# A change to a kernel

A Trainium2 kernel in raw Bass. Each change is traced through the code before it is run; then its result is given, and at the end why.

## The inputs

The reference program's inputs, by name, type and shape:

~~~text
x: float32 [64, 64, 128]
ctx_1024: float32 [64, 64, 128]
g_xattn: float32 [1]
g_ffn: float32 [1]
L0_xattn_ln1_g: float32 [128]
L0_xattn_ln1_b: float32 [128]
L0_xattn_ln2_g: float32 [128]
L0_xattn_ln2_b: float32 [128]
L0_xattn_Wq: float32 [128, 128]
L0_xattn_Wk: float32 [128, 128]
L0_xattn_Wv: float32 [128, 128]
L0_xattn_Wfc: float32 [128, 128]
L0_ffn_Wg: float32 [128, 8]
L0_ffn_Ws1: float32 [128, 256]
L0_ffn_Ws3: float32 [128, 256]
L0_ffn_Ws2: float32 [256, 128]
L0_ffn_We1: float32 [8, 128, 256]
L0_ffn_We3: float32 [8, 128, 256]
L0_ffn_We2: float32 [8, 256, 128]
~~~

## The kernel

This version passes the check below. Parts that the changes do not touch are left out, as marked.

~~~python
from contextlib import ExitStack
import concourse.bass as bass
from concourse import mybir
ALU = mybir.AluOpType
ACT = mybir.ActivationFunctionType
AX_X = mybir.AxisListType.X
F32 = mybir.dt.float32
F32R = mybir.dt.float32r
I32 = mybir.dt.int32
P = 128
EPS = 1e-5
def gated_attention_and_experts(nc, x, ctx_in, g_xattn, g_ffn, ln1_g, ln1_b, ln2_g, ln2_b,
                                wq, wk, wv, wfc, wg, ws1, ws3, ws2, we1, we3, we2, out, w_dram):
    B, L, D = x.shape
    E, _, F = we1.shape
    HEADS = 16
    HD = D // HEADS
    SCALE = float(HD) ** -0.5
    NT = B * L // P
    HG = HEADS // 2
    CG = HG * HD
    NE = E + 1
    FH = F // P
    CH = 4
    NC = NT // CH
    CT = CH * P
    UP = 2 * F
    EW = UP + FH * D
    WALL = NE * EW
    WSL = 2 * P
    SPLITS = WALL // WSL
    WS_FROM = NT - 1 - SPLITS
    T = B * L
    ROWS = CT
    SLOTS = (2 * T + E * (ROWS - 1)) // ROWS
    JMAX = T // ROWS
    DYN = SLOTS - E
    XROWS = (E - 1) * T + (DYN + 1) * ROWS
    XW = D + 2
    NOWHERE = 1000.0
    ZROWS = 8
    YROWS = 2 * T + SLOTS * ROWS
    XALL = -(-XROWS // (P * ZROWS)) * P * ZROWS
    WBUF = 3
    RING = 6
    XBUF = 4
    SHARED = NC
    BEFORE = 6
    UNITS = SHARED + SLOTS
    GROUPS = [(0, 8), (8, 16), (16, 24), (24, 28), (28, 32)]
    NG = len(GROUPS)
    VW = 2 * HD + 2
    NHP = HEADS // 2
    assert B % 2 == 0 and L == 64 and D == P and WALL % WSL == 0 and 0 < WS_FROM < 6 and T % ROWS == 0 and NT == 32
    xt = x.rearrange("(t b) l d -> (b l) t d", b=2)
    ct = ctx_in.rearrange("(t b) l d -> (b l) t d", b=2)
    ot = out.rearrange("(t b) l d -> (b l) t d", b=2)
    xs = nc.dram_tensor("expert_rows", (XALL, XW), F32).ap()
    ys = nc.dram_tensor("token_sums", (YROWS, D), F32).ap()
    with ExitStack() as stack:
        def sb(name, shape, dt=F32):
            return stack.enter_context(nc.sbuf_tensor(name, shape, dt))
        def sem(name):
            return stack.enter_context(nc.semaphore(name))
# ... lines 65 to 79 left out
        gate3 = sb("gate3", [P, 1])
        ident = sb("ident", [P, P])
        head_ab = sb("head_ab", [P, 2, HG])
        head_mask = sb("head_mask", [P, HG])
# ... lines 84 to 86 left out
        var_x = sb("var_x", [P, 1])
        var_b_eps = sb("var_b_eps", [P, 2])
        rstd_b = sb("rstd_b", [P, 2, 2])
        scale_in = sb("scale_in", [P, 2, 2])
        minus_half = sb("minus_half", [P, 2])
        eps = sb("eps", [P, 2])
        norm = sb("norm", [P, 2, 2, D])
        sT = sb("sT", [P, 2, D])
        tT = sb("tT", [P, 2, D])
        k_st = sb("k_st", [P, 2, 2, L])
        k_mask = sb("k_mask", [P, 2, 2, HG, L])
        qT = sb("qT", [P, 2, P])
        v_mov = sb("v_mov", [P, 2, NHP, 2, VW])
        row_max = sb("row_max", [P, 2, HEADS])
        prob = sb("prob", [P, 2, HEADS, L])
        probT = sb("probT", [P, 2, NHP, P])
        inv_sum = sb("inv_sum", [P, NHP, 2])
        attn = sb("attn", [P, 2, D])
        attnT = sb("attnT", [P, 2, D])
        stats2 = sb("stats2", [P, 6])
        mv2 = sb("mv2", [P, 2, 2])
        xT_f32 = sb("xT_f32", [P, 2, D])
        order = sb("order", [P, E])
        top1 = sb("top1", [P, NT])
        top2 = sb("top2", [P, NT])
        rank = sb("rank", [P, NT])
        share = sb("share", [P, NT])
        GT = max(z - a for a, z in GROUPS)
        gate_tmp = sb("gate_tmp", [P, 5, GT * E])
        chosen = sb("chosen", [P, E * GT])
# ... lines 117 to 126 left out
        earlier = sb("earlier", [P, E, E])
# ... lines 128 to 146 left out
        yrows = prob[:, :, :, :].rearrange("p b h k -> p (b h k)")[:, FH * CT:2 * FH * CT].rearrange("p (m q) -> p m q", m=2)
        act_g = probT[:, :, :, :].rearrange("p b h q -> p (b h q)")[:, 0:FH * CT].rearrange("p (f q) -> p f q", f=FH)
        yT = k_mask[:, :, :, :, :].rearrange("p b s h k -> p (b s h k)")[:, 0:2 * CT].rearrange("p (m q) -> p m q", m=2)
        xrows = c_sb[:, 0:XBUF * CH, :].rearrange("p (m k) d -> p m k d", m=XBUF)
# ... lines 151 to 153 left out
        h_lo = sb("h_lo", [P, 2, FH, CT], F32R)
        def by_tile(v):
            return v.rearrange("p (t e) -> p t e", e=E)
        ps = stack.enter_context(nc.psum_tensor("ps", [P, 8, 512], F32))
        p_in = ps[:, 0, 0:2 * D].rearrange("p (a d) -> p a d", a=2)
        p_x2 = ps[:, 0, 2 * D:3 * D]
        p_x2_turn = ps[:, 6, 0:D]
        p_x2_late = ps[:, 7, 0:D]
        p_q = ps[:, 1, 0:P]
        p_v = ps[:, 1, 256:256 + 2 * CG].rearrange("p (a h d) -> p a h d", a=2, d=HD)
        p_s = ps[:, 2:4, :].rearrange("p g (h k) -> p (g h) k", k=L)
        p_pT = ps[:, 4:6, :]
        p_o = ps[:, 6, 0:NHP * 2 * VW].rearrange("p (h b v) -> p h b v", h=NHP, b=2)
        p_out = ps[:, 7, 0:D]
        p_k = ps[:, 7, D:D + P]
        p_rank = ps[:, 7, 2 * D:2 * D + P]
        p_totals = ps[:, 7, 2 * D + 64:2 * D + 64 + E]
        p_logit = ps[:, 7, 2 * D:2 * D + NT * E].rearrange("p (t e) -> p t e", e=E)
        x_in = [sem(f"x_in{i}") for i in range(4)]
        c_in = [sem(f"c_in{i}") for i in range(4)]
        w_in = sem("w_in")
        small_in = sem("small_in")
        w_slice_in = [sem(f"w_slice_in{i}") for i in range(RING)]
        out_done = sem("out_done")
        ident_zero = sem("ident_zero")
        consts_ready = sem("consts_ready")
        mask_step = sem("mask_step")
        mask_ready = sem("mask_ready")
        v_static = sem("v_static")
        gate_ready = sem("gate_ready")
        stats_done = sem("stats_done")
# ... lines 185 to 194 left out
        k_out = sem("k_out")
        q_out = sem("q_out")
        v_out = sem("v_out")
        k_masked = sem("k_masked")
        s_ready = sem("s_ready")
        max_done = sem("max_done")
        s_shifted = sem("s_shifted")
        exp_done = sem("exp_done")
        prob_turned = sem("prob_turned")
        probT_done = sem("probT_done")
        o_ready = sem("o_ready")
        inv_done = sem("inv_done")
        attn_ready = sem("attn_ready")
        attn_turned = sem("attn_turned")
        attnT_ready = sem("attnT_ready")
        fc_ready = sem("fc_ready")
        x2_ready = sem("x2_ready")
        stats2_done = sem("stats2_done")
        aggr2_done = sem("aggr2_done")
        xT_f32_ready = sem("xT_f32_ready")
        xn2_ready = sem("xn2_ready")
        xn2_turned = sem("xn2_turned")
        xT_lo_ready = sem("xT_lo_ready")
        w_hi_ready = sem("w_hi_ready")
        w_split = sem("w_split")
        logits_ready = sem("logits_ready")
        gate_exp = sem("gate_exp")
# ... lines 222 to 233 left out
        ranked = sem("ranked")
# ... lines 235 to 255 left out
        FIRST, LAST = -3, NT + 5
        def attention_steps(step, first, unit):
            for t in range(FIRST, LAST + 1):
                step(t, t % 2)
                if t == NT:
                    first()
                if NT < t < LAST:
                    unit(t - NT - 1)
        EARLY = LAST - NT - 1
        def expert_units(unit):
            for n in range(EARLY, UNITS):
                unit(n)
        def within(i):
            return not isinstance(i, int) or 0 <= i < NT
        def reused(i, n=2):
            return not isinstance(i, int) or i >= n
        def up_bank(f, which):
            return 2 * (1 - f) + which
        def slot_of(n):
            return n - BEFORE if BEFORE <= n < BEFORE + SLOTS else None
        def chunk_of(n):
            return n if n < BEFORE else n - SLOTS
        def w_of(n, low):
            s = slot_of(n)
            if s is not None and s >= E:
                return (wbuf_lo if low else wbuf_hi)[:, (s - E) % WBUF, :]
            e = E if s is None else s
            return (w_lo if low else w_hi)[:, e * EW:(e + 1) * EW]
        def w_up(n, low, which, f):
            at = which * F + f * P
            return w_of(n, low)[:, at:at + P]
        def w_down(n, low, f):
            at = UP + f * D
            return w_of(n, low)[:, at:at + D]
        def x_chunk(n):
            return chunk_of(n) if slot_of(n) is None else slot_of(n) % 2
        def xT_tile(t, i):
            flat = t[:, :, :].rearrange("p c t -> p (c t)")
            return flat[:, i * P:(i + 1) * P] if isinstance(i, int) else flat[:, bass.ts(i, P)]
        def splits(t):
            return not isinstance(t, int) or WS_FROM <= t < WS_FROM + SPLITS
        def w_slice(t):
            t = t - WS_FROM
            return slice(t * WSL, (t + 1) * WSL) if isinstance(t, int) else bass.ts(t, WSL)
        GATE_STEP = [14, 22, 30, 34, None]
        COUNT_STEP = [16, 24, 32, 36, None]
        RANK_STEP = [17, 25, 33, 37, None]
        TAIL_UNIT = 4
        TURN_FROM = 1
        def turned_in(n):
            if n == BEFORE - 1:
                return [BEFORE, BEFORE + 1]
            return [n + 2] if n >= BEFORE and slot_of(n + 2) is not None else []
        def scatter_tiles(t):
            if 18 <= t < NT:
                return range(t - 18, t - 17)
            return {NT: [14], NT + 1: [15], NT + 2: [16, 17], NT + 3: [18, 19], NT + 4: [20, 21],
                    NT + 5: [22, 23]}.get(t, [])
        def x2_bank(t):
            return p_x2 if t <= NT else p_x2_turn if t == NT + 1 else p_x2_late
        IN_FROM = [0, 4, 8, 20]
# ... lines 317 to 325 left out
            def load_slice(j):
                if j >= RING:
                    sp.wait_ge(w_split, j - RING + 1)
                e, part = divmod(j, 3)
                if part < 2:
                    src = ((we1, we3)[part][e] if e < E else (ws1, ws3)[part])
                    to = w_raw[:, j % RING, :]
                else:
                    src = (we2[e] if e < E else ws2).rearrange("(h f) d -> f h d", f=P)
                    to = w_raw[:, j % RING, :].rearrange("p (h d) -> p h d", h=FH)
                sp.dma_start(to, src).then_inc(w_slice_in[j % RING], 16)
            def clear_rows(n):
                sp.dma_start(blocks[n], zeros[:, :]).then_inc(rows_zero, 16)
# ... lines 339 to 346 left out
            def load_rows(s):
                at = s * T if s < E else sp.value_load(slot_row[0:1, s - E:s - E + 1], min_val=0, max_val=XROWS - ROWS)
                if s >= XBUF:
                    sp.wait_ge(rows_lo, s - XBUF + 1)
                rows = xs[at:at + ROWS, :] if s < E else xs[bass.ds(at, ROWS), :]
                sp.dma_start(xrows[:, s % XBUF, :, :].rearrange("p k d -> p (k d)"),
                             rows.rearrange("(p r) d -> p (r d)", p=P)).then_inc(xrows_in[s % XBUF], 16)
            def load_weights(s):
                b = (s - E) % WBUF
                e = sp.value_load(slot_w[0:1, s - E:s - E + 1], min_val=0, max_val=(E - 1) * EW)
                if s - E >= WBUF:
                    sp.wait_ge(y_ready, BEFORE + s - WBUF + 1)
                for to, of in ((wbuf_hi, w_hi), (wbuf_lo, w_lo)):
                    sp.dma_start(to[:, b, :].bitcast(F32), of[:, bass.ds(e, EW)].bitcast(F32)).then_inc(wbuf_in[b], 16)
# ... lines 361 to 386 left out
        def _(pool):
            pool.memset(ident[:, :], 0.0).then_inc(ident_zero, 1)
            pool.memset(head_ab[:, :, :], 1.0).then_inc(mask_step, 1)
            pool.wait_ge(ident_zero, 1)
# ... lines 391 to 393 left out
            pool.affine_select(out=head_ab[:, :, :], in_=head_ab[:, :, :], compare_op=ALU.is_ge, fill=0.0, base=0,
                               pattern=[[-CG, 2], [-HD, HG]], channel_multiplier=1).then_inc(mask_step, 1)
            pool.wait_ge(mask_step, 2)
            pool.affine_select(out=head_ab[:, :, :], in_=head_ab[:, :, :], compare_op=ALU.is_ge, fill=0.0,
                               base=HD - 1, pattern=[[CG, 2], [HD, HG]], channel_multiplier=-1).then_inc(mask_step, 1)
            pool.wait_ge(mask_step, 3)
            pool.tensor_tensor(head_mask[:, :], head_ab[:, 0, :], head_ab[:, 1, :], ALU.add).then_inc(mask_ready, 1)
            pool.wait_ge(mask_ready, 1)
            pool.iota(order[:, :], [[-1, E]], base=E, channel_multiplier=0,
                      allow_small_or_imprecise_dtypes=True).then_inc(consts_ready, 1)
            pool.memset(minus_half[:, :], -0.5)
            pool.memset(eps[:, :], EPS).then_inc(scale_step, 1)
            pool.wait_ge(scale_step, 1)
            SC = 6
            def tables():
# ... lines 409 to 411 left out
                pool.iota(c_sb[:, :, D].rearrange("p (c k) -> p c k", k=CH), [[CT, NC], [1, CH]], base=0,
                          channel_multiplier=CH, allow_small_or_imprecise_dtypes=True).then_inc(table_step, 1)
                pool.wait_ge(table_step, 1)
                pool.tensor_scalar(c_sb[:, :, D], c_sb[:, :, D], 1.0 / T, None, ALU.mult)
# ... lines 416 to 435 left out
            def scatter(i):
                pool.wait_ge(pos_ready, 1 + [i < z for _, z in GROUPS].index(True))
                if i == 0:
                    pool.wait_ge(rows_zero, 16 * (XALL // (P * ZROWS)))
                for k in range(2):
                    pool.indirect_dma_start(out=xs, out_offset=bass.IndirectOffsetOnAxis(pos[:, k, i:i + 1], 0),
                                            in_=c_sb[:, i, :], in_offset=None).then_inc(scattered, 16)
            def variance_late(i, b):
                pool.wait_ge(aggr2_done, i + 1)
                pool.tensor_tensor(var_b_eps[:, 1:2], mv2[:, b, 1:2], eps[:, 0:1], ALU.add).then_inc(var2_done, 1)
                pool.wait_ge(var2_done, i + 1)
            def scale_late(i, b):
                pool.wait_ge(xn2_ready, i - 1)
                pool.tensor_tensor(rstd_b[:, b, 1:2], var_b_eps[:, 1:2], minus_half[:, 1:2],
                                   ALU.pow).then_inc(tail_step, 1)
                pool.wait_ge(tail_step, i - (NT - 6) + 1)
            def step(t, b):
# ... lines 453 to 455 left out
                if within(i):
# ... lines 457 to 465 left out
                    pool.wait_ge(scale_step, at + 2)
                    pool.tensor_tensor(var_x[:, :], mv[:, b, 1, 1:2], one, ALU.mult).then_inc(scale_step, 1)
                    pool.wait_ge(scale_step, at + 3)
                    pool.tensor_tensor(var_x[:, :], var_x[:, :], one, ALU.mult).then_inc(scale_step, 1)
                    pool.wait_ge(scale_step, at + 4)
                    pool.tensor_tensor(var_b_eps[:, 0:1], var_x[:, :], eps[:, 0:1], ALU.add).then_inc(scale_step, 1)
                if within(i2) and not (isinstance(t, int) and t > NT):
                    variance_late(i2, b)
                if within(i):
# ... lines 475 to 480 left out
                    pool.wait_ge(scale_step, at + 6)
                    pool.tensor_tensor(one, rstd_b[:, b, 0:1], one, ALU.mult).then_inc(scale_ready, 1)
                    pool.wait_ge(scale_ready, i + 1)
                elif within(i2) and t <= NT:
                    scale_late(i2, b)
                i = t + 1
                if within(i):
# ... lines 488 to 491 left out
                    pool.tensor_tensor(k_mask[:, m, :, :, :],
                                       k_st[:, m, :, :].unsqueeze(2).broadcast_to(shape),
                                       head_mask[:, :].unsqueeze(1).unsqueeze(3).broadcast_to(shape),
                                       ALU.mult).then_inc(k_masked, 1)
                i = t - 5
                if within(i):
# ... lines 498 to 513 left out
            def scatter_sums(n):
                s = slot_of(n)
                pool.wait_ge(y_taken, n + 1)
                for k in range(CH):
                    pool.indirect_dma_start(out=ys, out_offset=bass.IndirectOffsetOnAxis(y_at[:, s, k:k + 1], 0),
                                            in_=yrows[:, s % 2, k * D:(k + 1) * D], in_offset=None).then_inc(
                                                ys_stored[s % 2], 16)
            def unit(n):
                if n == TAIL_UNIT:
                    for i in range(24, 28):
                        scatter(i)
                if n == TAIL_UNIT + 1:
                    for i in range(28, 32):
                        scatter(i)
                if n >= TURN_FROM and slot_of(n - 1) is not None:
                    scatter_sums(n - 1)
# ... lines 530 to 532 left out
        def _(act):
# ... lines 534 to 542 left out
            def gate_exponentials(g):
                t0, t1 = GROUPS[g]
                if g > 0:
                    act.wait_ge(pos_ready, g)
                act.wait_ge(logits_ready, t1)
                act.activation(by_tile(gate_tmp[:, 0, 0:(t1 - t0) * E]), p_logit[:, t0:t1, :], ACT.Exp,
                               scale=-1.0).then_inc(gate_exp, 1)
            def step(t, b):
                m = 1 - b
                i = t - 1
                if within(i):
                    act.wait_ge(s_shifted, i + 1)
                    act.activation(prob[:, m, :, :], prob[:, m, :, :], ACT.Exp, scale=SCALE).then_inc(exp_done, 1)
                if within(t):
                    if isinstance(t, int) and t == 0:
                        act.wait_ge(v_static, 2)
                    if reused(t):
                        act.wait_ge(o_ready, t - 1)
                    for s in range(2):
                        r = slice(L * s, L * s + L)
                        last = act.activation(v_mov[r, b, :, :, HD * s:HD * s + HD],
                                              p_v[r, :, :, :].rearrange("p a h d -> p h a d"), ACT.Copy)
                    last.then_inc(v_out, 1)
                i = t + 1
                if within(i):
                    act.wait_ge(norm_turned, i + 1)
                    if reused(i):
                        act.wait_ge(qv_ready, i - 1)
                    act.activation(sT[:, m, :], p_in[:, 0, :], ACT.Identity, bias=ln_sb[:, 1:2], scale=ln_sb[:, 0:1])
                    act.activation(tT[:, m, :], p_in[:, 1, :], ACT.Identity, bias=ln_sb[:, 3:4],
                                   scale=ln_sb[:, 2:3]).then_inc(sT_ready, 1)
                if within(t + 1):
                    act.wait_ge(k_ready, t + 2)
                if within(t - 2):
                    act.wait_ge(attn_turned, t - 1)
                if t in GATE_STEP:
                    gate_exponentials(GATE_STEP.index(t))
                i = t + 1
                if within(i):
                    if reused(i):
                        act.wait_ge(k_masked, i - 1)
                    act.activation(k_st[:, m, :, :].rearrange("p s k -> p (s k)"), p_k, ACT.Copy).then_inc(k_out, 1)
                i = t - 2
                if within(i):
                    if reused(i):
                        act.wait_ge(fc_ready, i - 1)
                    act.activation(attnT[:, b, :], p_out, ACT.Copy).then_inc(attnT_ready, 1)
                i = t - 1
                if within(i):
                    for half in range(2):
                        act.wait_ge(prob_turned, i * 2 + half + 1)
                        if reused(i) and half == 0:
                            act.wait_ge(o_ready, i - 1)
                        pairs = slice(half * NHP // 2, (half + 1) * NHP // 2)
                        act.activation(probT[:, m, pairs, :].rearrange("p h q -> p (h q)"), p_pT[:, half, :],
                                       ACT.Copy).then_inc(probT_done, 1)
                i = t + 1
                if within(i):
                    act.wait_ge(qv_ready, i + 1)
                    if reused(i):
                        act.wait_ge(s_ready, i - 1)
                    act.activation(qT[:, m, :], p_q, ACT.Copy).then_inc(q_out, 1)
                i = t - 5
                if within(i):
                    act.wait_ge(xn2_turned, i + 1)
                    act.activation(xT_tile(xT_hi, i), x2_bank(t), ACT.Copy)
                    if reused(i):
                        act.wait_ge(xT_lo_ready, i - 1)
                        act.wait_ge(logits_ready, i - 1)
                    act.activation(xT_f32[:, m, :], x2_bank(t), ACT.Copy).then_inc(xT_f32_ready, 1)
                if splits(t):
                    s = w_slice(t)
                    ring = (t - WS_FROM) % RING
                    act.wait_ge(w_slice_in[ring], 16 * ((t - WS_FROM) // RING + 1))
                    act.activation(w_hi[:, s], w_raw[:, ring, :], ACT.Copy).then_inc(w_hi_ready, 1)
            def silu(n):
                for f in range(FH):
                    act.wait_ge(g_ready, n * FH + f + 1)
                    if n > 0:
                        act.wait_ge(h_done, (n - 1) * FH + f + 1)
                    else:
                        act.wait_ge(o_ready, NT)
                    act.activation(act_g[:, f, :], ps[:, up_bank(f, 0), :], ACT.Silu).then_inc(silu_done, 1)
            def high(n):
                for f in range(FH):
                    act.wait_ge(h_done, n * FH + f + 1)
                    if n >= 2:
                        act.wait_ge(y_ready, n - 1)
                    act.activation(h_hi[:, n % 2, f, :], h[:, f, :], ACT.Copy).then_inc(h_hi_done, 1)
            def high_rows(n):
                act.wait_ge(rows_turned, slot_of(n) + 1)
                act.wait_ge(g_ready, (x_chunk(n) + 1 if slot_of(n) < 2 else n - 1) * FH)
                act.activation(xT_hi[:, x_chunk(n), :], ps[:, 7, :], ACT.Copy).then_inc(rows_hi, 1)
            def take_sums(n):
                act.wait_ge(y_ready, n + 1)
                if n >= 2:
                    act.wait_ge(y_turned, n - 1)
                act.activation(yT[:, n % 2, :], ps[:, 4 + n % 2, :], ACT.Copy).then_inc(yT_ready, 1)
            def unit(n):
                if n == 0:
# ... lines 643 to 658 left out
            def scale_sums():
                for c in range(NC):
                    act.wait_ge(got[c], 16 * 2)
                    if c == 0:
                        act.wait_ge(shares_ready, 1)
                    for i in range(c * CH, (c + 1) * CH):
                        last = act.activation(got1[:, i, :], got1[:, i, :], ACT.Copy, scale=top1[:, i:i + 1])
                    last.then_inc(scaled, 1)
            attention_steps(step, lambda: silu(0), unit)
            expert_units(unit)
            scale_sums()
        @block.vector
        def _(dve):
            dve.memset(v_mov[:, :, :, :, :], 0.0).then_inc(v_static, 1)
            dve.wait_ge(v_static, 1)
            dve.memset(v_mov[0:L, :, :, :, 2 * HD:2 * HD + 1], 1.0)
            dve.memset(v_mov[L:P, :, :, :, 2 * HD + 1:2 * HD + 2], 1.0).then_inc(v_static, 1)
            count = [0]
            def then(instruction):
                count[0] += 1
                instruction.then_inc(route, 1)
                dve.wait_ge(route, count[0])
            def routing(g, part):
                t0, t1 = GROUPS[g]
                tiles, m = slice(t0, t1), t1 - t0
                full = [P, m, E]
                gt, gt2, pick1, pick2, key = (by_tile(gate_tmp[:, k, 0:m * E]) for k in range(5))
                late = order[:, :].unsqueeze(1).broadcast_to(full)
                def spread(v):
                    return v.unsqueeze(2).broadcast_to(full)
                def turned(v):
                    return v[:, 0:E * m].rearrange("p (e t) -> p t e", e=E)
                def pick(scores, top, picked):
                    then(dve.tensor_tensor(key, scores, spread(top), ALU.is_equal))
                    then(dve.tensor_tensor(key, key, late, ALU.mult))
                    then(dve.tensor_reduce(rank[:, tiles], key, AX_X, ALU.max))
                    then(dve.tensor_tensor(picked, key, spread(rank[:, tiles]), ALU.is_equal))
                if part == 0:
                    if g == 0:
                        then(dve.tensor_scalar(gate3[:, :], gate[:, 1:2], 1.0 / 3.0, None, ALU.mult))
                        dve.wait_ge(tables_ready, 1)
                        dve.wait_ge(consts_ready, 2)
                    dve.wait_ge(gate_exp, g + 1)
                    then(dve.tensor_scalar(gt, gt, 1.0, None, ALU.add))
                    then(dve.reciprocal(gt, gt))
                    then(dve.tensor_reduce(top1[:, tiles], gt, AX_X, ALU.max))
                if part == 1:
                    pick(gt, top1[:, tiles], pick1)
                if part == 2:
                    dve.tensor_scalar(c_sb[:, tiles, D + 1], rank[:, tiles], -1.0, float(E + 1), ALU.mult, ALU.add)
                    then(dve.scalar_tensor_tensor(out=gt2, in0=pick1, scalar=-4.0, in1=gt, op0=ALU.mult, op1=ALU.add))
                    then(dve.tensor_reduce(top2[:, tiles], gt2, AX_X, ALU.max))
                if part == 3:
                    pick(gt2, top2[:, tiles], pick2)
                if part == 4:
# ... lines 714 to 716 left out
                    then(dve.tensor_tensor_scan(out=so_far[:, 0:E * m], data0=begins[m][:, :],
                                                data1=chosen[:, 0:E * m], initial=0.0, op0=ALU.mult, op1=ALU.add))
                    sums = so_far[:, 0:E * m].rearrange("p (e t) -> p e t", e=E)[:, :, m - 1]
                    dve.tensor_tensor(carry[:, g + 1, :], carry[:, g, :], sums, ALU.add).then_inc(counted, 1)
# ... lines 721 to 735 left out
            def shares():
                then(dve.tensor_tensor(share[:, :], top1[:, :], top2[:, :], ALU.add))
                then(dve.reciprocal(share[:, :], share[:, :]))
                then(dve.tensor_scalar(share[:, :], share[:, :], gate3[:, 0:1], None, ALU.mult))
                dve.tensor_tensor(top1[:, :], top1[:, :], share[:, :], ALU.mult)
                dve.tensor_tensor(top2[:, :], top2[:, :], share[:, :], ALU.mult).then_inc(shares_ready, 1)
            def slot_table():
                def over(v, shape, axis):
                    return v.unsqueeze(axis).broadcast_to(shape)
# ... lines 745 to 758 left out
                then(dve.tensor_tensor(slot_at[:, :], slot_at[:, :], slot_c[:, :], ALU.subtract))
                dve.tensor_scalar(slot_row[:, :], slot_at[:, :], float(ROWS), None, ALU.mult).then_inc(slots_ready, 1)
            def normalise(i, b):
                if within(i):
                    dve.wait_ge(scale_ready, i + 1)
                    if reused(i):
                        dve.wait_ge(norm_turned, i - 1)
                    dve.tensor_scalar(norm[:, b, 0, :], c_sb[:, i, 0:D], mv[:, b, 0, 0:1], scale_in[:, b, 0:1],
                                      ALU.subtract, ALU.mult)
                    dve.tensor_scalar(norm[:, b, 1, :], x_sb[:, i, :], mv[:, b, 1, 0:1], scale_in[:, b, 1:2],
                                      ALU.subtract, ALU.mult).then_inc(norm_ready, 1)
            def step(t, b):
                m = 1 - b
# ... lines 772 to 813 left out
                if within(i):
# ... lines 815 to 818 left out
                    dve.tensor_scalar(c_sb[:, i, 0:D], x_sb[:, i, :], mv2[:, b, 0:1], rstd_b[:, b, 1:2], ALU.subtract,
                                      ALU.mult).then_inc(xn2_ready, 1)
                i = t - 2
                if within(i):
                    dve.wait_ge(fc_ready, i + 1)
                if t in RANK_STEP:
                    places(RANK_STEP.index(t))
                if within(i):
                    if isinstance(i, int) and i == 0:
                        dve.wait_ge(gate_ready, 1)
                    dve.scalar_tensor_tensor(out=x_sb[:, i, :], in0=p_out, scalar=gate[:, 0:1], in1=x_sb[:, i, :],
                                             op0=ALU.mult, op1=ALU.add).then_inc(x2_ready, 1)
                if within(t - 3):
                    dve.wait_ge(stats2_done, t - 2)
                    if reused(t - 3):
                        dve.wait_ge(xn2_ready, t - 4)
                if within(t + 3):
                    dve.wait_ge(stats_done, t + 4)
                i = t - 1
                if within(i):
                    dve.wait_ge(o_ready, i + 1)
                    for s in range(2):
                        r = slice(L * s, L * s + L)
                        last = dve.reciprocal(inv_sum[r, :, :], p_o[r, :, s, 2 * HD:VW])
                    last.then_inc(inv_done, 1)
                if within(t - 3):
                    dve.bn_aggr(mv2[:, m, :], stats2[:, :]).then_inc(aggr2_done, 1)
                if within(t + 3):
                    dve.bn_aggr(mv[:, m, 0, :], stats[:, 0, :])
                    dve.bn_aggr(mv[:, m, 1, :], stats[:, 1, :]).then_inc(aggr_done, 1)
                if within(i):
                    dve.wait_ge(inv_done, i + 1)
                    if reused(i):
                        dve.wait_ge(attn_turned, i - 1)
                    for s in range(2):
                        r = slice(L * s, L * s + L)
                        last = dve.tensor_tensor(
                            attn[r, m, :].rearrange("p (h s d) -> p h s d", s=2, d=HD),
                            p_o[r, :, s, 0:2 * HD].rearrange("p h (s d) -> p h s d", s=2),
                            inv_sum[r, :, :].unsqueeze(3).broadcast_to([L, NHP, 2, HD]), ALU.mult)
                    last.then_inc(attn_ready, 1)
            def hidden(n):
                for f in range(FH):
                    dve.wait_ge(u_ready, n * FH + f + 1)
                    dve.wait_ge(silu_done, n * FH + f + 1)
                    if n > 0:
                        dve.wait_ge(low_done, (n - 1) * FH + f + 1)
                    dve.tensor_tensor(h[:, f, :], ps[:, up_bank(f, 1), :], act_g[:, f, :], ALU.mult).then_inc(h_done, 1)
                for f in range(FH):
                    dve.wait_ge(h_hi_done, n * FH + f + 1)
                    if n >= 2:
                        dve.wait_ge(y_ready, n - 1)
                    dve.tensor_tensor(h_lo[:, n % 2, f, :], h[:, f, :], h_hi[:, n % 2, f, :].bitcast(F32),
                                      ALU.subtract).then_inc(low_done, 1)
            def low_rows(n):
# ... lines 874 to 882 left out
                c = x_chunk(n)
                dve.tensor_tensor(xT_lo[:, c, :], ps[:, 7, :], xT_hi[:, c, :].bitcast(F32), ALU.subtract)
                dve.wait_ge(second_found, s + 1)
                dve.scalar_tensor_tensor(out=y_at[:, s, :], in0=second[:, s % 2, :], scalar=float(T),
                                         in1=nowhere[:, s, :], op0=ALU.mult, op1=ALU.min).then_inc(rows_lo, 1)
            def add_sums(n):
                dve.wait_ge(y_turned, n + 1)
                s = slot_of(n)
                if s is None:
                    c = chunk_of(n)
                    to = x_sb[:, c * CH:(c + 1) * CH, :].rearrange("p t d -> p (t d)")
                    dve.scalar_tensor_tensor(out=to, in0=ps[:, 6, :], scalar=gate3[:, 0:1], in1=to, op0=ALU.mult,
                                             op1=ALU.add).then_inc(y_taken, 1)
                else:
                    if s >= 2:
                        dve.wait_ge(ys_stored[s % 2], 64 * (s // 2))
                    dve.tensor_copy(yrows[:, s % 2, :], ps[:, 6, :]).then_inc(y_taken, 1)
            def unit(n):
                if n == TAIL_UNIT:
# ... lines 902 to 916 left out
            def combine():
                for c in range(NC):
# ... lines 919 to 921 left out
                    for i in range(c * CH, (c + 1) * CH):
                        last = dve.scalar_tensor_tensor(out=x_sb[:, i, :], in0=got2[:, i, :], scalar=top2[:, i:i + 1],
                                                        in1=x_sb[:, i, :], op0=ALU.mult, op1=ALU.add)
                    last.then_inc(first_added, 1)
                    dve.wait_ge(first_added, c + 1)
                    dve.wait_ge(scaled, c + 1)
# ... lines 928 to 934 left out
        def _(pe):
            pe.wait_ge(consts_ready, 1)
            pe.wait_ge(w_in, 64)
            def count_before(g):
                t0, t1 = GROUPS[g]
                m = (t1 - t0) * E
                pe.wait_ge(counted, g + 1)
                pe.matmul(p_rank[:, 0:m], not_before[:, :], chosen[:, 0:m], start=True, stop=False)
                pe.matmul(p_rank[:, 0:m], ones[:, :], so_far[:, 0:m], start=False, stop=False)
                pe.matmul(p_rank[:, 0:m].rearrange("p (e t) -> p e t", e=E), ones[:, :],
                          carry[:, g, :].unsqueeze(2).broadcast_to([P, E, t1 - t0]), start=False,
                          stop=True).then_inc(ranked, 1)
            def step(t, b):
                m = 1 - b
# ... lines 949 to 954 left out
                if within(t):
                    pe.wait_ge(q_out, t + 1)
                    pe.wait_ge(k_masked, t + 1)
                    if reused(t, 1):
                        pe.wait_ge(s_shifted, t)
                if within(i):
                    if within(t - 6):
                        pe.wait_ge(xT_f32_ready, t - 5)
                    if reused(i, 1):
                        pe.wait_ge(sT_ready, i)
                    pe.wait_ge(norm_ready, i + 1)
                    pe.transpose(p_in[:, 0, :], norm[:, m, 0, :], ident[:, :])
                    pe.transpose(p_in[:, 1, :], norm[:, m, 1, :], ident[:, :]).then_inc(norm_turned, 1)
                if within(t):
                    for g in range(2):
                        for s in range(2):
                            c = slice(CG * g, CG * g + CG)
                            o = slice(L * s, L * s + L)
                            last = pe.matmul(ps[o, 2 + g, :], qT[c, b, o],
                                             k_mask[c, b, s, :, :].rearrange("p h k -> p (h k)"), start=True, stop=True)
                    last.then_inc(s_ready, 1)
                if within(t - 3) or within(t - 6):
                    pe.wait_ge(x2_ready, min(t - 2, NT) if isinstance(t, int) else t - 2)
                i = t - 6
                if within(i):
                    pe.wait_ge(xT_f32_ready, i + 1)
                    if t > NT and t in GATE_STEP:
                        pe.wait_ge(gate_exp, GATE_STEP.index(t) + 1)
                    pe.matmul(p_logit[:, i, :], xT_f32[:, b, :], wg_raw[:, :], start=True,
                              stop=True).then_inc(logits_ready, 1)
                i = t + 1
                if within(i):
                    pe.wait_ge(sT_ready, i + 1)
                    if reused(i, 1):
                        pe.wait_ge(k_out, i)
                    pe.matmul(p_k, wk_sb[:, :], sT[:, m, :], start=True, stop=True).then_inc(k_ready, 1)
                if t in RANK_STEP:
                    count_before(RANK_STEP.index(t))
                i = t - 2
                if within(i):
                    pe.wait_ge(attn_ready, i + 1)
                    pe.transpose(p_out, attn[:, b, :], ident[:, :]).then_inc(attn_turned, 1)
                i = t - 1
                if within(i):
                    pe.wait_ge(exp_done, i + 1)
                    flat = prob[:, m, :, :].rearrange("p h k -> p (h k)")
                    for half in range(2):
                        if reused(i, 1):
                            pe.wait_ge(probT_done, i * 2 - 1 + half)
                        for hp in range(half * NHP // 2, (half + 1) * NHP // 2):
                            last = pe.transpose(ps[:, 4 + half, (hp % 4) * P:(hp % 4 + 1) * P],
                                                flat[:, hp * P:(hp + 1) * P], ident[:, :])
                        last.then_inc(prob_turned, 1)
                i = t + 1
                if within(i):
                    if reused(i, 1):
                        pe.wait_ge(v_out, i)
                    pe.matmul(p_q, wq_sb[:, :], tT[:, m, :], start=True, stop=True)
                    for s in range(2):
                        for o in range(2):
                            last = pe.matmul(p_v[L * o:L * o + L, s, :, :], sT[:, m, L * s:L * s + L],
                                             wv_sb[:, :].rearrange("p (h o d) -> p o h d", o=2, d=HD)[:, o, :, :],
                                             start=True, stop=True)
                    last.then_inc(qv_ready, 1)
                i = t - 2
                if within(i):
                    pe.wait_ge(attnT_ready, i + 1)
                    if within(t + 1):
                        pe.wait_ge(k_out, t + 2)
                    pe.matmul(p_out, attnT[:, b, :], wfc_sb[:, :], start=True, stop=True).then_inc(fc_ready, 1)
                i = t - 5
                if within(i):
                    pe.wait_ge(xn2_ready, i + 1)
                    if not within(t + 1) and reused(i, 1):
                        pe.wait_ge(xT_f32_ready, i)
                    if isinstance(t, int) and t == NT + 1:
                        pe.wait_ge(attn_ready, NT)
                    pe.transpose(x2_bank(t), c_sb[:, i, 0:D], ident[:, :]).then_inc(xn2_turned, 1)
                i = t - 1
                if within(i):
                    pe.wait_ge(v_out, i + 1)
                    pe.wait_ge(probT_done, i * 2 + 2)
                    if reused(i, 1):
                        pe.wait_ge(attn_ready, i)
                    for hp in range(NHP):
                        last = pe.matmul(p_o[:, hp, :, :].rearrange("p b v -> p (b v)"), probT[:, m, hp, :],
                                         v_mov[:, m, hp, :, :].rearrange("p b v -> p (b v)"), start=True, stop=True)
                    last.then_inc(o_ready, 1)
            def up_half(n, f):
                c = x_chunk(n)
                for which, done in ((1, u_ready), (0, g_ready)):
                    if n > 0:
                        pe.wait_ge(h_done if which else silu_done, (n - 1) * FH + f + 1)
                    o = ps[:, up_bank(f, which), :]
                    pe.matmul(o, w_up(n, False, which, f), xT_hi[:, c, :], start=True, stop=False)
                    pe.matmul(o, w_up(n, False, which, f), xT_lo[:, c, :], start=False, stop=False)
                    pe.matmul(o, w_up(n, True, which, f), xT_hi[:, c, :], start=False, stop=True).then_inc(done, 1)
            def up(n):
                s = slot_of(n)
                if s is None:
                    pe.wait_ge(xT_lo_ready, (chunk_of(n) + 1) * CH)
                else:
                    pe.wait_ge(rows_lo, s + 1)
                    if s >= E:
                        pe.wait_ge(wbuf_in[(s - E) % WBUF], 32 * ((s - E) // WBUF + 1))
                for f in range(FH):
                    up_half(n, f)
            def down(n):
                m = n % 2
                for f in range(FH):
                    pe.wait_ge(low_done, n * FH + f + 1)
                    if f == 0 and n >= 2:
                        pe.wait_ge(yT_ready, n - 1)
                    o = ps[:, 4 + m, :]
                    hi = h_hi[:, m, f, :]
                    pe.matmul(o, w_down(n, False, f), hi, start=f == 0, stop=False)
                    pe.matmul(o, w_down(n, True, f), hi, start=False, stop=False)
                    last = pe.matmul(o, w_down(n, False, f), h_lo[:, m, f, :], start=False, stop=f == FH - 1)
                last.then_inc(y_ready, 1)
            def turn_rows(n):
                s = slot_of(n)
                pe.wait_ge(xrows_in[s % XBUF], 16 * (s // XBUF + 1))
                if s > 0:
                    pe.wait_ge(rows_lo, s)
                else:
                    pe.wait_ge(slots_ready, 1)
                for k in range(CH):
                    last = pe.transpose(ps[:, 7, k * P:(k + 1) * P], xrows[:, s % XBUF, k, 0:D], ident[:, :])
                last.then_inc(rows_turned, 1)
            def turn_sums(n):
                pe.wait_ge(yT_ready, n + 1)
                if n == 0:
                    pe.wait_ge(xT_f32_ready, NT - 3)
                else:
                    pe.wait_ge(y_taken, n)
                for k in range(CH):
                    last = pe.transpose(ps[:, 6, k * P:(k + 1) * P], yT[:, n % 2, k * P:(k + 1) * P], ident[:, :])
                last.then_inc(y_turned, 1)
            def first():
                pe.wait_ge(xT_f32_ready, NT - 4)
                up_half(0, 1)
            def unit(n):
                if n == TAIL_UNIT + 1:
                    pe.wait_ge(gate_exp, NG)
                    pe.wait_ge(counted, NG)
                    pe.matmul(p_totals, ones[:, :], carry[:, NG, :], start=True, stop=True).then_inc(totals_ready, 1)
                    count_before(NG - 1)
                if n == BEFORE - 1:
# ... lines 1103 to 1115 left out
_INS = ['x', 'ctx_1024', 'g_xattn', 'g_ffn', 'L0_xattn_ln1_g', 'L0_xattn_ln1_b', 'L0_xattn_ln2_g', 'L0_xattn_ln2_b',
        'L0_xattn_Wq', 'L0_xattn_Wk', 'L0_xattn_Wv', 'L0_xattn_Wfc', 'L0_ffn_Wg', 'L0_ffn_Ws1', 'L0_ffn_Ws3',
        'L0_ffn_Ws2', 'L0_ffn_We1', 'L0_ffn_We3', 'L0_ffn_We2']
_OUTS = [((64, 64, 128), 'float32')]
def kernel(**inputs):
# ... lines 1121 to 1126 left out
    for name in _INS:
        a = _np.ascontiguousarray(inputs[name])
        arrays[f"in_{name}_dram"] = a
        args.append(nc.dram_tensor(f"in_{name}_dram", a.shape, _mybir.dt.from_np(a.dtype), kind="ExternalInput").ap())
    for i, (shape, dtype) in enumerate(_OUTS):
        dt = _mybir.dt.from_np(_np.dtype(dtype))
        args.append(nc.dram_tensor(f"out_{i}_dram", shape, dt, kind="ExternalOutput").ap())
    args.append(nc.dram_tensor("routing_weights", (32, 8, 128), _mybir.dt.float32).ap())
# ... lines 1135 to 1139 left out
~~~

## The check

Each version is built for the chip and then run in the instruction-level simulator with its race detector on. The run must end, and the outputs must be finite and agree with the reference within bounds. A version can fail by a data race, a semaphore race, a deadlock, NaN or inf, wrong values, a read of memory that it has not written, or a refusal by the build. The simulator fills memory that was never written with NaN and refuses most reads of bytes that still belong to an earlier tile.

## Change 1, to the kernel above

~~~diff
--- before.py
+++ after.py
@@ -49,7 +49,8 @@
     UNITS = SHARED + SLOTS
     GROUPS = [(0, 8), (8, 16), (16, 24), (24, 28), (28, 32)]
     NG = len(GROUPS)
-    VW = 2 * HD + 2
+    QW = 4 * HD
+    QT = D // QW
     NHP = HEADS // 2
     assert B % 2 == 0 and L == 64 and D == P and WALL % WSL == 0 and 0 < WS_FROM < 6 and T % ROWS == 0 and NT == 32
     xt = x.rearrange("(t b) l d -> (b l) t d", b=2)
@@ -96,12 +97,12 @@
         k_st = sb("k_st", [P, 2, 2, L])
         k_mask = sb("k_mask", [P, 2, 2, HG, L])
         qT = sb("qT", [P, 2, P])
-        v_mov = sb("v_mov", [P, 2, NHP, 2, VW])
+        v_st = sb("v_st", [P, 2, 2, QT, 3, 2 * HD])
+        head_ones = sb("head_ones", [P, 3, 2 * HD])
         row_max = sb("row_max", [P, 2, HEADS])
         prob = sb("prob", [P, 2, HEADS, L])
         probT = sb("probT", [P, 2, NHP, P])
-        inv_sum = sb("inv_sum", [P, NHP, 2])
-        attn = sb("attn", [P, 2, D])
+        inv_sum = sb("inv_sum", [P, P])
         attnT = sb("attnT", [P, 2, D])
         stats2 = sb("stats2", [P, 6])
         mv2 = sb("mv2", [P, 2, 2])
@@ -163,7 +164,8 @@
         p_v = ps[:, 1, 256:256 + 2 * CG].rearrange("p (a h d) -> p a h d", a=2, d=HD)
         p_s = ps[:, 2:4, :].rearrange("p g (h k) -> p (g h) k", k=L)
         p_pT = ps[:, 4:6, :]
-        p_o = ps[:, 6, 0:NHP * 2 * VW].rearrange("p (h b v) -> p h b v", h=NHP, b=2)
+        p_oT = ps[:, 6, 0:P]
+        p_sumT = ps[:, 4, 0:P]
         p_out = ps[:, 7, 0:D]
         p_k = ps[:, 7, D:D + P]
         p_rank = ps[:, 7, 2 * D:2 * D + P]
@@ -205,8 +207,7 @@
         o_ready = sem("o_ready")
         inv_done = sem("inv_done")
         attn_ready = sem("attn_ready")
-        attn_turned = sem("attn_turned")
-        attnT_ready = sem("attnT_ready")
+        sums_ready = sem("sums_ready")
         fc_ready = sem("fc_ready")
         x2_ready = sem("x2_ready")
         stats2_done = sem("stats2_done")
@@ -560,8 +561,8 @@
                         act.wait_ge(o_ready, t - 1)
                     for s in range(2):
                         r = slice(L * s, L * s + L)
-                        last = act.activation(v_mov[r, b, :, :, HD * s:HD * s + HD],
-                                              p_v[r, :, :, :].rearrange("p a h d -> p h a d"), ACT.Copy)
+                        last = act.activation(v_st[r, b, :, :, 0:3:2, HD * s:HD * s + HD].rearrange("p a j u d -> p (a j) u d"),
+                                              p_v[r, :, :, :].rearrange("p a (j u) d -> p (a j) u d", u=2), ACT.Copy)
                     last.then_inc(v_out, 1)
                 i = t + 1
                 if within(i):
@@ -573,8 +574,6 @@
                                    scale=ln_sb[:, 2:3]).then_inc(sT_ready, 1)
                 if within(t + 1):
                     act.wait_ge(k_ready, t + 2)
-                if within(t - 2):
-                    act.wait_ge(attn_turned, t - 1)
                 if t in GATE_STEP:
                     gate_exponentials(GATE_STEP.index(t))
                 i = t + 1
@@ -582,11 +581,6 @@
                     if reused(i):
                         act.wait_ge(k_masked, i - 1)
                     act.activation(k_st[:, m, :, :].rearrange("p s k -> p (s k)"), p_k, ACT.Copy).then_inc(k_out, 1)
-                i = t - 2
-                if within(i):
-                    if reused(i):
-                        act.wait_ge(fc_ready, i - 1)
-                    act.activation(attnT[:, b, :], p_out, ACT.Copy).then_inc(attnT_ready, 1)
                 i = t - 1
                 if within(i):
                     for half in range(2):
@@ -669,10 +663,12 @@
             scale_sums()
         @block.vector
         def _(dve):
-            dve.memset(v_mov[:, :, :, :, :], 0.0).then_inc(v_static, 1)
+            dve.memset(v_st[:, :, :, :, :, :], 0.0)
+            dve.memset(head_ones[:, :, :], 0.0).then_inc(v_static, 1)
             dve.wait_ge(v_static, 1)
-            dve.memset(v_mov[0:L, :, :, :, 2 * HD:2 * HD + 1], 1.0)
-            dve.memset(v_mov[L:P, :, :, :, 2 * HD + 1:2 * HD + 2], 1.0).then_inc(v_static, 1)
+            for s in range(2):
+                last = dve.memset(head_ones[L * s:L * s + L, 0:3:2, HD * s:HD * s + HD], 1.0)
+            last.then_inc(v_static, 1)
             count = [0]
             def then(instruction):
                 count[0] += 1
@@ -836,11 +832,8 @@
                     dve.wait_ge(stats_done, t + 4)
                 i = t - 1
                 if within(i):
-                    dve.wait_ge(o_ready, i + 1)
-                    for s in range(2):
-                        r = slice(L * s, L * s + L)
-                        last = dve.reciprocal(inv_sum[r, :, :], p_o[r, :, s, 2 * HD:VW])
-                    last.then_inc(inv_done, 1)
+                    dve.wait_ge(sums_ready, i + 1)
+                    dve.reciprocal(inv_sum[:, :], p_sumT).then_inc(inv_done, 1)
                 if within(t - 3):
                     dve.bn_aggr(mv2[:, m, :], stats2[:, :]).then_inc(aggr2_done, 1)
                 if within(t + 3):
@@ -848,15 +841,10 @@
                     dve.bn_aggr(mv[:, m, 1, :], stats[:, 1, :]).then_inc(aggr_done, 1)
                 if within(i):
                     dve.wait_ge(inv_done, i + 1)
+                    dve.wait_ge(o_ready, i + 1)
                     if reused(i):
-                        dve.wait_ge(attn_turned, i - 1)
-                    for s in range(2):
-                        r = slice(L * s, L * s + L)
-                        last = dve.tensor_tensor(
-                            attn[r, m, :].rearrange("p (h s d) -> p h s d", s=2, d=HD),
-                            p_o[r, :, s, 0:2 * HD].rearrange("p h (s d) -> p h s d", s=2),
-                            inv_sum[r, :, :].unsqueeze(3).broadcast_to([L, NHP, 2, HD]), ALU.mult)
-                    last.then_inc(attn_ready, 1)
+                        dve.wait_ge(fc_ready, i - 1)
+                    dve.tensor_tensor(attnT[:, m, :], p_oT, inv_sum[:, :], ALU.mult).then_inc(attn_ready, 1)
             def hidden(n):
                 for f in range(FH):
                     dve.wait_ge(u_ready, n * FH + f + 1)
@@ -982,18 +970,14 @@
                         pe.wait_ge(gate_exp, GATE_STEP.index(t) + 1)
                     pe.matmul(p_logit[:, i, :], xT_f32[:, b, :], wg_raw[:, :], start=True,
                               stop=True).then_inc(logits_ready, 1)
+                if t in RANK_STEP:
+                    count_before(RANK_STEP.index(t))
                 i = t + 1
                 if within(i):
                     pe.wait_ge(sT_ready, i + 1)
                     if reused(i, 1):
                         pe.wait_ge(k_out, i)
                     pe.matmul(p_k, wk_sb[:, :], sT[:, m, :], start=True, stop=True).then_inc(k_ready, 1)
-                if t in RANK_STEP:
-                    count_before(RANK_STEP.index(t))
-                i = t - 2
-                if within(i):
-                    pe.wait_ge(attn_ready, i + 1)
-                    pe.transpose(p_out, attn[:, b, :], ident[:, :]).then_inc(attn_turned, 1)
                 i = t - 1
                 if within(i):
                     pe.wait_ge(exp_done, i + 1)
@@ -1001,6 +985,8 @@
                     for half in range(2):
                         if reused(i, 1):
                             pe.wait_ge(probT_done, i * 2 - 1 + half)
+                            if half == 0:
+                                pe.wait_ge(inv_done, i)
                         for hp in range(half * NHP // 2, (half + 1) * NHP // 2):
                             last = pe.transpose(ps[:, 4 + half, (hp % 4) * P:(hp % 4 + 1) * P],
                                                 flat[:, hp * P:(hp + 1) * P], ident[:, :])
@@ -1018,7 +1004,7 @@
                     last.then_inc(qv_ready, 1)
                 i = t - 2
                 if within(i):
-                    pe.wait_ge(attnT_ready, i + 1)
+                    pe.wait_ge(attn_ready, i + 1)
                     if within(t + 1):
                         pe.wait_ge(k_out, t + 2)
                     pe.matmul(p_out, attnT[:, b, :], wfc_sb[:, :], start=True, stop=True).then_inc(fc_ready, 1)
@@ -1036,9 +1022,19 @@
                     pe.wait_ge(probT_done, i * 2 + 2)
                     if reused(i, 1):
                         pe.wait_ge(attn_ready, i)
-                    for hp in range(NHP):
-                        last = pe.matmul(p_o[:, hp, :, :].rearrange("p b v -> p (b v)"), probT[:, m, hp, :],
-                                         v_mov[:, m, hp, :, :].rearrange("p b v -> p (b v)"), start=True, stop=True)
+                    for u in range(2):
+                        for j in range(QT):
+                            last = pe.matmul(p_sumT[QW * j:QW * j + QW, :],
+                                             head_ones[:, u:u + 2, :].rearrange("p k d -> p (k d)"),
+                                             probT[:, m, 2 * j + u, :], start=u == 0, stop=u == 1)
+                    last.then_inc(sums_ready, 1)
+                    for a in range(2):
+                        q = slice(L * a, L * a + L)
+                        for u in range(2):
+                            for j in range(QT):
+                                last = pe.matmul(p_oT[QW * j:QW * j + QW, q],
+                                                 v_st[:, m, a, j, u:u + 2, :].rearrange("p k d -> p (k d)"),
+                                                 probT[:, m, 2 * j + u, q], start=u == 0, stop=u == 1)
                     last.then_inc(o_ready, 1)
             def up_half(n, f):
                 c = x_chunk(n)
~~~

### Trace

1. Hunks in order.
 - Constants: VW goes; QW = 4*8 = 32 and QT = 128/32 = 4 arrive.
 - SBUF: v_mov becomes v_st [P,2,2,4,3,16] plus head_ones [P,3,16]; inv_sum grows to [P,128]; attn goes.
 - PSUM: p_o becomes p_oT (bank 6, columns 0:128); p_sumT takes bank 4, columns 0:128.
 - Semaphores: attn_turned and attnT_ready go; sums_ready arrives.
 - ACT: V copy goes to v_st; the attn_turned wait and the attnT copy go.
 - DVE: start-up memsets; a reciprocal of p_sumT; one multiply writing attnT.
 - PE: count_before moves ahead of the k matmul; the attn transpose goes; an inv_done wait is added; fc waits on attn_ready; sums and transposed output replace p_o.

2. Is the V layout right? p_v at partition half o holds head 2h+o of batch a. The copy takes h = 2j+u into block 2u of v_st, at columns 8s. `0:3:2` over three blocks gives 0 and 2. In v_st the steps are a = 192 and j = 48; 192 = 4*48, so (a j) merges. In p_v, a = 64 and j = 16; 64 = 4*16 merges too. Both operands are [64,8,2,8].

3. Does `v_st[..., u:u+2, :]` place heads correctly? u=0 gives [V(2j), 0]; u=1 gives [0, V(2j+1)]. Feature row is 32j+16u+8s+d, with head 4j+2u+s, times 8 the same number. For j=3, u=1, s=1, d=7 the row is 127. The operand is 128 by 32, the moving operand `probT[:, m, 2*j+u, q]` is 128 by 64, so out is 32 by 64. Queries in half a use batch a's V, as the former code selected with s. head_ones gives each head's key sum on the same eight rows for all 128 queries. `p_oT * inv_sum` is thus attention transposed, the lhsT that `pe.matmul(p_out, attnT[:, b, :], wfc_sb)` takes.

4. Do the start flags destroy partial sums? For sums, u=0 starts j=0..3 in four different quadrants of bank 4, then u=1 adds into each. The PSUM page of the Trainium skill says a start clears the bank in the written quadrants only. For p_oT, a=1, u=0 clears bits of columns 0:64 as well, but a=0 has already had its u=1 matmul and only the bits are cleared, not data. Every row and column is written.

5. Operand legality: outputs start at partitions 0, 32, 64, 96 with 32 rows, the column tile positions the Trainium skill's TensorE page lists. The multiply has one PSUM input (p_oT) and one SBUF input. Reciprocal reads PSUM on DVE and writes fp32 SBUF. ACT's 64-row pieces start at 0 or 64. Sizes per partition: v_st 768 floats against 576, head_ones 48, inv_sum 128 against 16, attn minus 256: net +96 floats, 384 bytes.

6. Who writes v_st and head_ones first? The v_st memset has no increment; the head_ones memset after it gives v_static 1, DVE waits for it, then writes the ones, and the second gives v_static 2. VectorE is a strict FIFO in the skill's PSUM page, so v_static 1 follows the v_st memset. ACT waits `v_static, 2` at t=0 before copying V; PE waits `v_out, i + 1`. The zero blocks and the ones are covered through ACT.

7. Reuse of bank 4. At step t, i=t-1, PE waits `probT_done, i * 2 + 2` before the sums, so ACT has finished both halves. DVE reads after `sums_ready, i + 1`. Next step's transposes wait `inv_done, i`: t=1 none; t=2 wants 1 (tile 0); t=32 wants 31. After tile 31, the next bank 4 writer is down(0), behind low_done from DVE. DVE itself waited inv_done 32 in step 32; its units begin after that step.

8. Reuse of bank 6 and attnT. p_oT for tile i waits `attn_ready, i`, incremented by the multiply reading tile i-1. At t=33 p_x2_turn waits `attn_ready, NT`. attnT: DVE writes m (parity of t-1) for i=t-1; PE reads b at the next step for i=t-2, the same parity. Overwrite at tile i waits `fc_ready, i - 1`, tile i-2's fc; tile 2 wants 1. inv_sum has one buffer: the next reciprocal needs sums_ready, which PE issued after waiting attn_ready for the previous tile.

9. v_st and probT reuse: ACT's V copy of tile t waits `o_ready, t - 1`, and probT tile i waits `o_ready, i - 1`. The o matmuls follow the sums on PE, and TensorE matmuls complete in order, so both reads are done.

10. Does removing the ACT wait on attn_turned expose bank 7? ACT now reads p_logit and p_k after `k_ready, t + 2`. PE's next bank 7 write after the k matmul is fc, behind `k_out, t + 2` while t+1 < 32. At t=17 count_before would have been able to overlap ACT's p_k copy had it stayed after k; it now precedes k, so k_ready covers it. At t=14, 22, 30 gate_exponentials precedes the k copy on ACT, so k_out covers it as well.

11. Earlier readers against the moved count_before: ACT's previous p_k copy was waited for in PE step t-1 by k_out t+1 (t=17: 18). DVE's p_out read is covered by `x2_ready, t - 2` (15, tile 14), before the logit matmul. Thus bank 7 is quiet when it starts. Its matmuls end before other groups start, so bits are safe. At t=33 and 37 there is no k matmul and the order hardly changes.

12. Late steps: ACT at t=34 reads logits. Could fc of tile 31 (PE step 33) still write bank 7? ACT in step 33 waits `xn2_turned, 29`, and that transpose follows fc on PE. PE's own writes at t=34 wait gate_exp 4. DVE's p_out read at step 33 is not ordered with this gate read by printed lines; could the hunk have opened that? The removed ACT copy preceded fc, so it never ordered ACT after DVE's x2 read; that pair's relation is untouched.

13. Deadlock? PE step 17 waits counted 1 before k. COUNT_STEP places that at 16; part of DVE's step is left out. ACT and Pool need k_ready 19 only for their own step 17 work. The new inv_done wait at PE step t needs sums from PE step t-1, and DVE reaches it after fc_ready from PE step t-1: no circle. fc's attn_ready t-1 needs o from step t-1. DVE's o_ready wait after reciprocal only waits for later matmuls of the same PE step, which wait on nothing from DVE in between.

14. Left out: hidden parts of step, unit, places, and some buffer lines. Printed lines hold no remaining use of v_mov, attn or attn_turned.

15. Weighing: algebra, flags, banks and reuse all close. The riskiest new access is the sums in bank 4 beside the transposes, closed by `pe.wait_ge(inv_done, i)`; next is bank 7 without attn_turned, closed by the moved count_before and k_out. The forecast is a pass.

Verdict before the run: it passes the check (chance of passing: 83 in 100).

### Result

The version passed the check. It also gave the right result on a Trainium2 chip.

## Why change 1 passed

A near version failed with a data race:

~~~text
PsumBankConflict: PSUM bank conflict (core 0): Activation READ(ps) and the earlier PE WRITE(ps) both use PSUM bank 7, partitions 0-31, and nothing orders them: the earlier instruction is PE instruction #773 and engine Activation is only synchronized with PE instructions through #770.
Prior Instruction I-6697 :  PE Matmult out=[dt.float32@ps_set+3840:[[4096, 128], [1, 64]]] in=[dt.float32@carry_set:[[48, 128], [1, 8], [0, 8]], dt.float32@ones_set:[[128, 128], [1, 128]]] start_tensor_calc=False stop_tensor_calc=True tile_size=(128, 128) tile_position=(0, 0)  update:S[ranked]++1
[cut]
~~~

From that version to this one:

~~~diff
--- before.py
+++ after.py
@@ -971,4 +971,6 @@
                     pe.matmul(p_logit[:, i, :], xT_f32[:, b, :], wg_raw[:, :], start=True,
                               stop=True).then_inc(logits_ready, 1)
+                if t in RANK_STEP:
+                    count_before(RANK_STEP.index(t))
                 i = t + 1
                 if within(i):
@@ -977,6 +979,4 @@
                         pe.wait_ge(k_out, i)
                     pe.matmul(p_k, wk_sb[:, :], sT[:, m, :], start=True, stop=True).then_inc(k_ready, 1)
-                if t in RANK_STEP:
-                    count_before(RANK_STEP.index(t))
                 i = t - 1
                 if within(i):
~~~

PSUM bank 7 is the tightest spot. It holds `p_k`, `p_rank`, `p_logit` and `p_out`, and the change removes `act.wait_ge(attn_turned, t - 1)` ahead of ACT's `p_k` copy. In the earlier kernel the attn transpose stood after `count_before` on PE, so that wait also held ACT back from the rank matmuls.

Now ACT waits only for `k_ready, t + 2`. Because `count_before(RANK_STEP.index(t))` stands before the k matmul, and the Trainium skill's TensorE page says matmuls complete in program order, `k_ready` also covers the rank matmuls. The next writer of the bank, fc, waits for `k_out, t + 2`.

The near version kept `count_before` after the k matmul. Its message has ACT ordered only through PE #770 and the conflicting write at #773, the third rank matmul: it updates `ranked` and reads `carry` from offset 0, so likely g = 0 at t = 17. #770 is likely the k matmul, and the ACT read likely the `p_k` copy; the message does not name either. The deciding rule, no unordered access by two engines to one bank and quadrant, comes from the PSUM page and from the message.

The trace in hindsight. The forecast was right. Step 10 decided it: it says `count_before` would have overlapped ACT's `p_k` copy "had it stayed after k", which is the near version's fault, and step 11 closes the other side with `k_out` 18 at t = 17. Step 13 names Pool in "ACT and Pool need k_ready 19"; only ACT's wait is printed, so that rests on left-out lines, as does its placing of the count at step 16. Step 6 takes completion of the first memset from FIFO order, which the page does not state in those words. The run shows no hang and no reported race; step 12's pair, DVE's `p_out` read and ACT's gate read at t = 34, stays unordered by printed lines and is untouched by the change.

To carry over. When a change removes a cross-engine wait, list every earlier instruction on the signalling engine that the wait also covered, and check that the remaining wait's increment still comes after each one that touches the same PSUM bank.
